# A change to a kernel

A Trainium2 kernel in Tile for eight cores. Each change is traced through the code before it is run; then its result is given, and at the end why.

## The inputs

From the reference program:

~~~python
kernel_name = 'mk_adaln_d1_jaxref_r8_06623f'
~~~

The reference program's inputs, by name, type and shape, before any split over the cores:

~~~text
L0_attn_x: bfloat16 [1, 1024, 256]
L0_attn_norm_w: bfloat16 [256]
L0_attn_wq: bfloat16 [2048, 256]
L0_attn_wk: bfloat16 [2048, 256]
L0_attn_wv: bfloat16 [2048, 256]
L0_attn_wo: bfloat16 [256, 2048]
L0_attn_qA: bfloat16 [16, 256]
L0_attn_qB: bfloat16 [2048, 16]
L0_attn_kA: bfloat16 [16, 256]
L0_attn_kB: bfloat16 [2048, 16]
L0_attn_vA: bfloat16 [16, 256]
L0_attn_vB: bfloat16 [2048, 16]
L0_attn_oA: bfloat16 [16, 2048]
L0_attn_oB: bfloat16 [256, 16]
L0_ffn_gate_w: bfloat16 [8, 256]
L0_ffn_w1: bfloat16 [8, 256, 176]
L0_ffn_w3: bfloat16 [8, 256, 176]
L0_ffn_w2: bfloat16 [8, 176, 256]
L0_ffn_sw1: bfloat16 [256, 352]
L0_ffn_sw3: bfloat16 [256, 352]
L0_ffn_sw2: bfloat16 [352, 256]
L0_c: bfloat16 [1, 256]
L0_wmod: bfloat16 [256, 1536]
~~~

## The kernel

This version passes the check below.

~~~python
import math
import ml_dtypes
import numpy as np
from concourse import bass, mybir
dt = mybir.dt
BF = dt.bfloat16
HF = dt.float16
F32 = dt.float32
ALU = mybir.AluOpType
AF = mybir.ActivationFunctionType
AX = mybir.AxisListType
ALL = ("core_a", "core_b", "hbm")
L = 1024
NT = 8
D = 256
NE, I, SI = 8, 176, 352
EI = NE * I
FI = EI + SI
NCH = 14
NWARM = 15
def input_shard_spec():
    return {
        "L0_attn_x": (None, ALL, None),
        "L0_attn_wq": (ALL, None),
        "L0_attn_wk": (ALL, None),
        "L0_attn_wv": (ALL, None),
        "L0_attn_wo": (None, ALL),
        "L0_attn_qB": (ALL, None),
        "L0_attn_kB": (ALL, None),
        "L0_attn_vB": (ALL, None),
        "L0_attn_oA": (None, ALL),
    }
def _tables():
    theta = (1.0 / 10000.0 ** (np.arange(64, dtype=np.float32) / 64)).astype(np.float32)
    ang = (np.arange(L, dtype=np.float32)[None, :] * theta[:, None]).astype(np.float32)
    rope = np.stack([np.cos(ang), np.sin(ang), -np.sin(ang)], 1)
    rope = np.concatenate([rope, rope], 0)
    p = (np.arange(128) % 64)[:, None]
    c = np.arange(128)[None, :]
    mask = np.where((c <= p + 64) & (c >= p + 1), 0.0, -1e30)
    mask0 = np.where(c >= 64, mask, -1e30)
    b = ml_dtypes.bfloat16
    small = np.concatenate([np.eye(128), mask, mask0], 1).astype(b)
    small = np.concatenate([small.view(np.uint16), np.eye(128).astype(np.float16).view(np.uint16)], 1).view(b)
    sel = np.repeat(np.eye(NE), I, axis=1)
    return rope.astype(np.float16), small, sel.astype(b)
def kernel(tc, ins, outs):
    nc = tc.nc
    out = outs[0]
    g = {k.replace("L0_", "").replace("attn_", "").replace("ffn_", ""): v for k, v in ins.items()}
    rope_np, small_np, sel_np = _tables()
    rope_d = nc.inline_tensor(rope_np, name="rope_tab")
    small_d = nc.inline_tensor(small_np, name="small_tab")
    sel_d = nc.inline_tensor(sel_np, name="sel_tab")
    groups = [list(range(8))]
    from contextlib import ExitStack
    with ExitStack() as st:
        cp = st.enter_context(tc.sbuf_pool(name="cp", bufs=1))
        wk2 = st.enter_context(tc.sbuf_pool(name="wk2", bufs=2))
        wk3 = st.enter_context(tc.sbuf_pool(name="wk3", bufs=3))
        pst = ExitStack()
        ps = pst.enter_context(tc.psum_pool(name="ps", bufs=1))
        def bank(nm):
            return ps.tile([128, 512], F32, name=nm)
        def pair(k):
            return ps.tile([128, 2, 512], F32, name=f"s{k}")
        man = ExitStack()
        man.enter_context(tc.manual_schedule())
        xt = cp.tile([128, D], BF, name="xt")
        ct = cp.tile([128, 2], BF, name="ct")
        wmv = g["wmod"].rearrange("(p k) n -> p k n", k=2)
        wmA = cp.tile([128, 2, 512], BF, name="wmA")
        small = cp.tile([128, 512], BF, name="small")
        ident = small[:, 0:128]
        masks = small[:, 128:384]
        ident16 = small[:, 384:512].bitcast(HF)
        wqkv = cp.tile([128, 3, 2, 256], BF, name="wqkv")
        la = cp.tile([16, 4, 256], BF, name="la")
        lb = cp.tile([128, 8, 16], BF, name="lb")
        nw = cp.tile([128, 2], BF, name="nw")
        wo = cp.tile([128, 2, 256], BF, name="wo")
        wmG = cp.tile([128, 2, 256], BF, name="wmG")
        wmB = cp.tile([128, 2, 768], BF, name="wmB")
        rope = cp.tile([128, 3, L], HF, name="rope")
        gw = cp.tile([8, 256], BF, name="gw")
        sel = cp.tile([128, EI], BF, name="sel")
        gates = cp.tile([128, 128], BF, name="gates")
        w1 = cp.tile([128, 2, FI], BF, name="w1")
        w3 = cp.tile([128, 2, FI], BF, name="w3")
        w2 = cp.tile([128, NCH, 256], BF, name="w2")
        v_al = cp.tile([128, NT, 256], HF, name="v_al")
        v_sh = cp.tile([128, NT, 256], HF, name="v_sh")
        kr = cp.tile([128, 2, 64 + L], HF, name="kr")
        mhalf = cp.tile([128, 1], F32, name="mhalf")
        warm = cp.tile([128, 256], BF, name="warm")
        scr = cp.tile([128, 2], F32, name="scr")
        def ld_w(eng, i, nm):
            eng.dma_start(out=wqkv[:, i], in_=g[nm].rearrange("(h p) i -> p h i", p=128))
        def ld_la(eng, i, nm):
            eng.dma_start(out=la[:, i, :], in_=g[nm][:, :])
        def ld_lb(eng, i, nm):
            eng.dma_start(out=lb[:, 2 * i : 2 * i + 2, :], in_=g[nm].rearrange("(h p) r -> p h r", p=128))
        nc.vector.memset(warm[:].bitcast(F32), 0.0)
        nc.vector.memset(sel[:].bitcast(F32), 0.0)
        nc.gpsimd.memset(mhalf[:], -0.5)
        nc.scalar.dma_start(out=ct[:], in_=g["c"][0].rearrange("(p k) -> p k", k=2))
        nc.sync.dma_start(out=xt[:], in_=g["x"][0])
        nc.sync.dma_start(out=wmA[:], in_=wmv[:, :, 0:512])
        nc.scalar.activation(scr[:, 0:1], mhalf[:], AF.Tanh)
        nc.sync.dma_start(out=small[:], in_=small_d[:, :])
        ld_lb(nc.gpsimd, 0, "qB")
        ld_lb(nc.gpsimd, 1, "kB")
        ld_la(nc.gpsimd, 0, "qA")
        ld_la(nc.gpsimd, 1, "kA")
        ld_w(nc.sync, 0, "wq")
        ld_w(nc.sync, 1, "wk")
        ld_w(nc.sync, 2, "wv")
        nc.sync.dma_start(out=wmG[:], in_=wmv[:, :, 512:768])
        nc.sync.dma_start(out=wo[:], in_=g["wo"].rearrange("(o p) d -> p o d", p=128))
        ld_lb(nc.sync, 3, "oB")
        ld_la(nc.sync, 3, "oA")
        rope_v = rope_d[:, :, :]
        nc.sync.dma_start(out=rope[:, :, 0:512], in_=rope_v[:, :, 0:512])
        h2all = cp.tile([128, 8, 256], HF, name="h2all")
        ag = ExitStack()
        cc = ag.enter_context(tc.collective(replica_groups=groups, shared_outs=[h2all[:]], sems=1))
        nc.vector.memset(v_sh[0:64, 0, :].bitcast(F32), 0.0)
        nc.vector.memset(kr[:, :, 0:64].bitcast(F32), 0.0)
        nc.vector.memset(gates[:].bitcast(F32), 0.0)
        wps = bank("q1")
        wpx = [wps]
        def warm_pe(n):
            for _ in range(n):
                nc.tensor.matmul(wpx[0][:, 0:256], lhsT=warm[:, 0:128], rhs=warm[:, 0:256], start=True, stop=True)
        warm_pe(NWARM)
        def ln_stats(src, nm):
            bs = cp.tile([128, 6], F32, name="bs" + nm)
            nc.vector.bn_stats(bs[:], src)
            mv = cp.tile([128, 2], F32, name="mv" + nm)
            nc.vector.bn_aggr(mv[:], bs[:])
            rs = cp.tile([128, 1], F32, name="rs" + nm)
            nc.gpsimd.tensor_scalar(rs[:], mv[:, 1:2], 1e-5, None, ALU.add)
            nc.gpsimd.tensor_tensor(rs[:], rs[:], mhalf[:], ALU.pow)
            return mv, rs
        mv1, rs1 = ln_stats(xt[:], "1")
        nc.gpsimd.dma_start(out=nw[:], in_=g["norm_w"].rearrange("(c p) -> p c", p=128), allow_slow_non_contiguous=True)
        ld_lb(nc.gpsimd, 2, "vB")
        ld_la(nc.gpsimd, 2, "vA")
        th = cp.tile([128, 2], F32, name="th")
        nc.scalar.activation(th[:], ct[:], AF.Tanh, scale=0.5)
        u32 = cp.tile([128, 2], F32, name="u32")
        nc.vector.scalar_tensor_tensor(u32[:], th[:], 1.0, ct[:], ALU.add, ALU.mult)
        u = cp.tile([128, 2, 2], BF, name="u")
        nc.vector.tensor_scalar(u[:, 0, :], u32[:], 0.5, None, ALU.mult)
        ub = cp.tile([128, 4, 128], BF, name="ub")
        nc.vector.tensor_copy(ub[:, 0:2], u[:, 0, :].unsqueeze(2).to_broadcast([128, 2, 128]))
        sx = [bank("x0"), bank("x1")]
        m_ca, m_sa = bank("q0")[:, 0:256], sx[1][:, 0:256]
        for m, off in ((m_ca, 256), (m_sa, 0)):
            for k in range(2):
                nc.tensor.matmul(m, lhsT=ub[:, k, :], rhs=wmA[:, k, off : off + 256], start=k == 0, stop=k == 1)
        xn1 = cp.tile([128, D], F32, name="xn1")
        nc.vector.tensor_scalar(xn1[:], xt[:], mv1[:, 0:1], rs1[:], ALU.subtract, ALU.mult)
        h1a = cp.tile([128, D], F32, name="h1a")
        nc.vector.scalar_tensor_tensor(h1a[:], m_ca, 1.0, xn1[:], ALU.add, ALU.mult)
        h1h = cp.tile([128, D], HF, name="h1h")
        nc.vector.tensor_tensor(h1h[:], h1a[:], m_sa, ALU.add)
        sq = cp.tile([128, D], F32, name="sq")
        ss = cp.tile([128, 1], F32, name="ss")
        nc.scalar.activation(sq[:], h1h[:], AF.Square, scale=1.0 / math.sqrt(D), accum_out=ss[:])
        sp0, sp1 = pair(0), pair(1)
        lbp = sx[0][0:16, :].bitcast(BF).rearrange("p (s d) -> p s d", s=8)
        lbt = cp.tile([16, 8, 128], HF, name="lbt")
        nws = cp.tile([128, 2, 2], F32, name="nws")
        wT = cp.tile([128, 2, 4, 128], HF, name="wT")
        wps2 = [t[:, 0, :].rearrange("p (m d) -> p m d", m=4) for t in (sp0, sp1)]
        def wslots():
            for i in (1, 0):
                for c in range(2):
                    wpv = wps2[c][:, 2 * i : 2 * i + 2, :].rearrange("p a (h d) -> p a h d", h=2)
                    for h in range(2):
                        yield i, c, h, wpv[:, :, h, :]
        for i, c, h, ov in wslots():
            nc.tensor.matmul(ov, lhsT=wqkv[:, i, h, 128 * c : 128 * c + 128], rhs=ident.rearrange("p (a d) -> p a d", a=2), start=i == 1 and h == 0, stop=False)
        for z in range(4):
            nc.tensor.transpose(lbp[:, z, :], lb[:, z, :], ident)
        nc.scalar.activation(lbt[:, 0:4], lbp[:, 0:4], AF.Copy, scale=1.0 / 16)
        wvp = sp0[:, 1, :].rearrange("p (c f) -> p c f", c=2)
        wop = sp1[:, 1, :].rearrange("p (h o f) -> p h o f", h=2, o=2)
        for c in range(2):
            for h in range(2):
                nc.tensor.matmul(wvp[:, c, 128 * h : 128 * h + 128], lhsT=wqkv[:, 2, h, 128 * c : 128 * c + 128], rhs=ident, start=c == 0 and h == 0, stop=False)
        for h in range(2):
            for o in range(2):
                nc.tensor.matmul(wop[:, h, o, :], lhsT=wo[:, o, 128 * h : 128 * h + 128], rhs=ident, start=h == 0 and o == 0, stop=False)
        wpx[0] = sx[1][:, 256:512]
        warm_pe(7)
        rr = cp.tile([128, 1], F32, name="rr")
        nc.gpsimd.tensor_scalar(rr[:], ss[:], 1e-6, None, ALU.add)
        nc.gpsimd.tensor_tensor(rr[:], rr[:], mhalf[:], ALU.pow)
        diag = cp.tile([128, 128], HF, name="diag")
        nc.vector.tensor_scalar(nws[:, :, 0], nw[:], 1.0 / math.sqrt(128.0), None, ALU.mult)
        nc.vector.tensor_copy(nws[:, :, 1], nw[:])
        nc.vector.tensor_scalar(diag[:], ident16, rr[:], None, ALU.mult)
        h2p = [bank(f"q{c}")[:, 0:128] for c in range(2)]
        mine = cp.tile([128, 256], HF, name="mine")
        for c in range(2):
            nc.tensor.matmul(h2p[c], lhsT=h1h[:, 128 * c : 128 * c + 128], rhs=diag[:], start=True, stop=True)
        for i, c, h, ov in wslots():
            nc.tensor.matmul(ov, lhsT=la[:, i, 128 * c : 128 * c + 128], rhs=lbt[:, 2 * i + h, :].rearrange("p (a d) -> p a d", a=2), start=False, stop=i == 0 and h == 1)
        nc.vector.tensor_copy(mine[:, 0:128], h2p[0])
        nc.scalar.copy(mine[:, 128:256], h2p[1])
        (r1,) = cc.sems
        cc.remote_dma_broadcast_einops(h2all[:], mine[:], remote_sem=r1, repeat="R p f -> S p R f")
        cc.wait_inc(r1, 16, acquire=[h2all[:]])
        ag.close()
        nc.vector.scalar_tensor_tensor(u[:, 1, :], u32[:], 0.5, u[:, 0, :], ALU.mult, ALU.subtract)
        nc.vector.tensor_copy(ub[:, 2:4], u[:, 1, :].unsqueeze(2).to_broadcast([128, 2, 128]))
        for z in range(4, 8):
            nc.tensor.transpose(lbp[:, z, :], lb[:, z, :], ident)
        nc.scalar.activation(wT[:, 0, 2:4, :], wps2[0][:, 2:4, :], AF.Copy, scale=nws[:, 0, 1:2])
        nc.vector.tensor_scalar(wT[:, 1, 2:4, :], wps2[1][:, 2:4, :], nws[:, 1, 1:2], None, ALU.mult)
        nc.scalar.activation(lbt[:, 4:8], lbp[:, 4:8], AF.Copy, scale=1.0 / 16)
        nc.vector.tensor_scalar(wT[:, 1, 0:2, :], wps2[1][:, 0:2, :], nws[:, 1, 0:1], None, ALU.mult)
        nc.scalar.activation(wT[:, 0, 0:2, :], wps2[0][:, 0:2, :], AF.Copy, scale=nws[:, 0, 0:1])
        gt = cp.tile([128, 2, 256], F32, name="gt")
        ga2 = cp.tile([128, 2, 256], F32, name="ga2")
        m_g0 = bank("q0")[:, 0:256]
        for q in range(4):
            nc.tensor.matmul(m_g0, lhsT=ub[:, q, :], rhs=wmG[:, q % 2, :], start=q == 0, stop=q == 3)
        ag_i = nc.vector.tensor_scalar(gt[:, 0], m_g0, 0.0, 2.0, ALU.is_ge, ALU.mult)
        nc.vector.tensor_scalar(gt[:, 0], gt[:, 0], -1.0, None, ALU.add)
        nc.vector.tensor_tensor(ga2[:, 0], gt[:, 0], m_g0, ALU.mult)
        ga = ga2[:, 0]
        nc.vector.scalar_tensor_tensor(ga, ga, 0.25, gt[:, 0], ALU.max, ALU.mult)
        wvT = cp.tile([128, 2, 256], HF, name="wvT")
        woT = cp.tile([128, 2, 256], HF, name="woT")
        for c in range(2):
            for h in range(2):
                nc.tensor.matmul(wvp[:, c, 128 * h : 128 * h + 128], lhsT=la[:, 2, 128 * c : 128 * c + 128], rhs=lbt[:, 4 + h, :], start=False, stop=c == 1 and h == 1)
        for h in range(2):
            for o in range(2):
                nc.tensor.matmul(wop[:, h, o, :], lhsT=la[:, 3, 128 * h : 128 * h + 128], rhs=lbt[:, 6 + o, :], start=False, stop=h == 1 and o == 1)
        for c in range(2):
            nc.scalar.activation(wvT[:, c, :], wvp[:, c, :], AF.Copy, scale=nws[:, c, 1:2])
        for h in range(2):
            nc.vector.tensor_tensor(woT[:, h, :], wop[:, h].rearrange("p o f -> p (o f)"), ga, ALU.mult)
        h1 = cp.tile([128, D], F32, name="h1")
        nc.vector.tensor_tensor(h1[:], h1a[:], m_sa, ALU.add)
        part = cp.tile([128, NT, 256], HF, name="part")
        T = 256
        NG = L // T
        warm16 = warm[:].bitcast(HF)
        G = {}
        J = {}
        def qk_mm(gi, i):
            qk = bank(f"q{i}")[:].rearrange("p (m t) -> p m t", m=2)
            for m in range(2):
                for c in range(2):
                    nc.tensor.matmul(
                        qk[:, m, :].rearrange("p (r t) -> p r t", t=128),
                        lhsT=wT[:, c, 2 * i + m, :], rhs=h2all[:, 2 * gi : 2 * gi + 2, 128 * c : 128 * c + 128],
                        start=c == 0, stop=c == 1)
            G["p", gi, i] = qk
        def qk_out(gi, i):
            b = wk3.tile([128, 2, T], HF, name=f"qkb{i}")
            nc.scalar.copy(b[:], G["p", gi, i])
            G[gi, i] = b
        def rope_cos(gi, i):
            ts = slice(gi * T, gi * T + T)
            t1 = wk3.tile([128, 2, T], HF, name=f"t1{i}")
            cos = rope[:, 0, ts].unsqueeze(1).to_broadcast([128, 2, T])
            nc.vector.tensor_tensor(t1[:], G[gi, i][:], cos, ALU.mult)
            G["c", gi, i] = t1
        def rope_sin(gi, i, fast=False):
            ts = slice(gi * T, gi * T + T)
            t1 = G["c", gi, i]
            t2 = wk3.tile([128, 2, T], HF, name=f"t2{i}")
            (nc.vector if i or fast else nc.gpsimd).tensor_tensor(t2[:], G[gi, i][:], rope[:, 1:3, ts], ALU.mult)
            if i:
                for a in range(2):
                    eng = nc.vector if fast and a == 0 else nc.gpsimd
                    eng.tensor_tensor(kr[:, a, 64 + gi * T : 64 + gi * T + T], t1[:, a, :], t2[:, 1 - a, :], ALU.add)
            else:
                G[gi] = (t1, t2)
        def v_mm(j0, dst):
            for k in range(2):
                for c in range(2):
                    nc.tensor.matmul(dst[:, 256 * k : 256 * k + 256], lhsT=h2all[:, j0 + k, 128 * c : 128 * c + 128], rhs=wvT[:, c, :], start=c == 0, stop=c == 1)
        def v_out(j0, n, src, eng):
            eng(v_al[:, j0 : j0 + n, :].rearrange("p j f -> p (j f)"), src)
        def v_shift(hf):
            j0 = 4 * hf
            n = 4 if hf == 0 else 3
            nc.sync.dma_start(out=v_sh[64:128, j0 : j0 + 4, :], in_=v_al[0:64, j0 : j0 + 4, :])
            nc.sync.dma_start(out=v_sh[0:64, j0 + 1 : j0 + 1 + n, :], in_=v_al[64:128, j0 : j0 + n, :])
        def scores(j):
            t1, t2 = G[j // 2]
            s = pair(j % 2)
            J[j] = dict(s=s)
            for ph in range(5):
                for sb in range(2):
                    for h in range(2):
                        hs = slice(64 * h, 64 * h + 64)
                        o = s[64 * sb : 64 * sb + 64, h, 0:128]
                        if ph == 0:
                            mk = 128 if (j == 0 and sb == 0) else 0
                            nc.tensor.matmul(o, lhsT=ident[hs, 64 * h : 64 * h + 64], rhs=masks[hs, mk : mk + 128], start=True, stop=False)
                            continue
                        trig, a = divmod(ph - 1, 2)
                        kc = 128 * j + 64 * sb
                        nc.tensor.matmul(
                            o, lhsT=(t1, t2)[trig][hs, a, 128 * (j % 2) + 64 * sb : 128 * (j % 2) + 64 * sb + 64],
                            rhs=kr[hs, a if trig == 0 else 1 - a, kc : kc + 128], start=False, stop=ph == 4)
        def row_max(j):
            J[j]["nm"] = nm = wk3.tile([128, 2], F32, name="nm")
            nc.vector.tensor_reduce(nm[:], J[j]["s"][:, :, 0:128], AX.X, ALU.max, negate=True)
        def exps(j):
            d = J[j]
            d["pb"] = wk3.tile([128, 2, 128], HF, name="pb")
            d["ls"] = wk3.tile([128, 2], F32, name="ls")
            for h in range(2):
                nc.scalar.activation(d["pb"][:, h, :], d["s"][:, h, 0:128], AF.Exp, bias=d["nm"][:, h : h + 1], accum_out=d["ls"][:, h : h + 1])
        def norm(j):
            d = J[j]
            rl = wk3.tile([128, 2], F32, name="rl")
            nc.vector.reciprocal(rl[:], d["ls"][:])
            for h in range(2):
                nc.vector.tensor_scalar(d["pb"][:, h, :], d["pb"][:, h, :], rl[:, h : h + 1], None, ALU.mult)
        def transp(j):
            d = J[j]
            d["x"] = bank(f"x{j % 2}")
            d["pT"] = d["x"][:, 256:384].bitcast(HF).rearrange("p (h q) -> p h q", h=2)
            for h in range(2):
                nc.tensor.transpose(d["pT"][:, h, :], d["pb"][:, h, :], ident16)
        def transp_out(j):
            d = J[j]
            d["pTs"] = wk3.tile([128, 2, 128], HF, name="pTs")
            nc.vector.tensor_copy(d["pTs"][:], d["pT"])
        def pv(j, nd):
            d = J[j]
            d["oT"] = oT = d["x"][:, 0:256].rearrange("p (h q) -> p h q", h=2)
            for h in range(2):
                for sb in range(2):
                    nc.tensor.matmul(oT[:, h, 64 * sb : 64 * sb + 64], lhsT=(v_sh, v_al)[sb][:, j, 128 * h : 128 * h + 128],
                                     rhs=d["pTs"][:, h, 64 * sb : 64 * sb + 64], start=True, stop=True)
            for _ in range(nd):
                nc.tensor.matmul(d["x"][:, 384:512], lhsT=d["pTs"][:, 0, :], rhs=warm16[:, 0:128], start=True, stop=True)
        def pv_out(j):
            d = J[j]
            d["oTs"] = wk3.tile([128, 2, 128], HF, name="oTs")
            nc.scalar.copy(d["oTs"][:], d["oT"])
        def wo_mm(j):
            d = J[j]
            for h in range(2):
                nc.tensor.matmul(d["x"][:, 0:256], lhsT=d["oTs"][:, h, :], rhs=woT[:, h, :], start=h == 0, stop=h == 1)
        def wo_out(j):
            nc.scalar.copy(part[:, j, :], J[j]["x"][:, 0:256])
        rl_i = nc.sync.dma_start(out=rope[:, :, 512:L], in_=rope_v[:, :, 512:L])
        tc.add_manual_dep(rl_i.ins, ag_i.ins.name, mybir.DependencyInfo(mybir.DependencyClass.Sync, mybir.DependencyReason.DATA), reason="behind the all-gather")
        nc.sync.dma_start(out=wmB[:], in_=wmv[:, :, 768:1536])
        nc.sync.dma_start(out=gw[:], in_=g["gate_w"][:, :])
        nc.sync.dma_start(out=sel[0:8, :], in_=sel_d[:, :])
        late = []
        for wt, sh in ((w1, "sw1"), (w3, "sw3")):
            late.append((wt[:, :, EI:FI], g[sh].rearrange("(p c) i -> p c i", c=2)))
        for e0 in (0, 4):
            if e0:
                late.append((w2[:, 11:13, :], g["sw2"][0:256, :].rearrange("(k p) o -> p k o", p=128)))
                late.append((w2[0:96, 13, :], g["sw2"][256:352, :]))
                w2v = g["w2"].rearrange("e i o -> (e i) o").rearrange("(k p) o -> p k o", p=128)
                late.append((w2[:, 0:6, :], w2v[:, 0:6]))
                late.append((w2[:, 6:11, :], w2v[:, 6:11]))
            for wt, ex in ((w1, "w1"), (w3, "w3")):
                for c in range(2):
                    late.append((
                        wt[:, c, e0 * I : (e0 + 4) * I].rearrange("p (e i) -> p e i", e=4),
                        g[ex].rearrange("e (p c) i -> p c e i", c=2)[:, c, e0 : e0 + 4],
                    ))
        def load(n):
            for _ in range(n):
                if late:
                    o, i = late.pop(0)
                    nc.sync.dma_start(out=o, in_=i)
        qk_mm(0, 1)
        qk_mm(0, 0)
        qk_out(0, 1)
        qk_out(0, 0)
        rope_cos(0, 1)
        rope_sin(0, 1, True)
        vp0 = [bank("x0"), bank("x1")]
        for b in range(2):
            v_mm(2 * b, vp0[b])
            v_out(2 * b, 2, vp0[b][:], nc.scalar.copy)
        v_shift(0)
        load(3)
        rope_cos(0, 0)
        rope_sin(0, 0, True)
        qk_mm(1, 1)
        scores(0)
        qk_out(1, 1)
        qk_mm(1, 0)
        row_max(0)
        vp1 = [bank("x0"), bank("x1")]
        for b in range(2):
            v_mm(4 + 2 * b, vp1[b])
        rope_cos(1, 1)
        rope_sin(1, 1)
        sbc = cp.tile([128, 4], F32, name="sbc")
        gwT = cp.tile([128, 2, 8], F32, name="gwT")
        gbh = cp.tile([128, 256], HF, name="gbh")
        w2g = cp.tile([128, NCH, 256], HF, name="w2g")
        xg = cp.tile([128, D], F32, name="xg")
        xgs = cp.tile([128, 2, D], HF, name="xgs")
        id32 = cp.tile([128, 128], F32, name="id32")
        def fold_gb(eng, a, b, rows=128):
            eng.tensor_tensor(w2g[0:rows, a:b, :], w2[0:rows, a:b, :], gbh[0:rows].unsqueeze(1).to_broadcast([rows, b - a, 256]), ALU.mult)
        mg = cp.tile([128, 256], F32, name="mg")
        def side(j):
            if j == 4:
                m_g = bank("q0")[:, 0:256]
                wg = wmB[:, :, 512:768]
                for q in range(4):
                    nc.tensor.matmul(m_g, lhsT=ub[:, q, :], rhs=wg[:, q % 2, :], start=q == 0, stop=q == 3)
                nc.vector.tensor_copy(mg[:], m_g)
                e, a, b = nc.gpsimd, gt[:, 1], ga2[:, 1]
                e.tensor_scalar(a, mg[:], 0.0, 2.0, ALU.is_ge, ALU.mult)
                e.tensor_scalar(a, a, -1.0, None, ALU.add)
                e.tensor_tensor(b, a, mg[:], ALU.mult)
                e.tensor_scalar(b, b, 0.25, None, ALU.max)
                e.tensor_tensor(gbh[:], b, a, ALU.mult)
                e.tensor_tensor(xg[:], h1[:], ga, ALU.mult)
                e.tensor_tensor(xg[:], xg[:], xt[:], ALU.add)
                e.tensor_copy(id32[:], ident)
            elif j == 5:
                m_b = bank("q1")
                for i, off in enumerate((0, 256)):
                    wmb = wmB[:, :, off : off + 256].rearrange("p k (m c) -> p k c m", c=2)
                    for c in range(2):
                        for q in range(4):
                            nc.tensor.matmul(
                                m_b[:, 2 * i + c : 2 * i + c + 1], lhsT=wmb[:, q % 2, c, :], rhs=u[:, q // 2, q % 2 : q % 2 + 1],
                                start=q == 0, stop=q == 3)
                nc.vector.tensor_copy(sbc[:, 0:2], m_b[:, 0:2])
                nc.vector.tensor_scalar(sbc[:, 2:4], m_b[:, 2:4], 1.0, None, ALU.add)
            elif j == 6:
                gwp = bank("q1")[:, 0:16].rearrange("p (c e) -> p c e", c=2)
                gwv = gw[:].rearrange("e (m c) -> e c m", c=2)
                for c in range(2):
                    nc.tensor.matmul(gwp[:, c, :], lhsT=gwv[:, c, :], rhs=small[0:8, 0:8], start=True, stop=True)
                nc.vector.tensor_copy(gwT[:], gwp)
        jobs = {-1: (2, 1), 0: (2, 0), 1: (3, 1), 2: (3, 0)}
        qk_mm(*jobs[-1])
        for j in range(NT + 2):
            if j + 1 < NT:
                scores(j + 1)
            if 1 <= j <= NT:
                transp(j - 1)
            if j < NT:
                exps(j)
            if j == 0:
                qk_out(1, 0)
                v_out(4, 2, vp1[0][:], nc.scalar.copy)
            if j in jobs:
                qk_mm(*jobs[j])
            if j - 1 in jobs:
                qk_out(*jobs[j - 1])
            if j >= 2:
                wo_mm(j - 2)
                wo_out(j - 2)
            if j == 0:
                v_out(6, 2, vp1[1][:], nc.vector.tensor_copy)
                v_shift(1)
                load(99)
                rope_cos(1, 0)
                rope_sin(1, 0)
            if j + 1 < NT:
                row_max(j + 1)
            if 1 <= j <= NT:
                transp_out(j - 1)
                pv(j - 1, 0 if j in jobs else 2)
                pv_out(j - 1)
            if j - 2 in jobs:
                rope_cos(*jobs[j - 2])
                rope_sin(*jobs[j - 2])
            if j < NT:
                norm(j)
            side(j)
        recv = cp.tile([128, 8, 256], HF, name="recv")
        with tc.collective(replica_groups=groups, shared_outs=[recv[:]], sems=1) as cc:
            (r1,) = cc.sems
            cc.remote_dma_broadcast_einops(recv[:], part[:], remote_sem=r1, rearrange="R p S f -> S p R f")
            cc.wait_inc(r1, 16, acquire=[recv[:]])
        pst.close()
        pm = st.enter_context(tc.psum_pool(name="pm", bufs=1))
        def pb1(k):
            return pm.tile([128, 512], F32, name=f"b{k}")
        nc.scalar.activation(scr[:, 1:2], part[:, 7, 255:256], AF.Silu)
        nc.vector.tensor_copy(xgs[:, 0], xg[:])
        nc.vector.tensor_tensor(xgs[:, 1], xg[:], xgs[:, 0], ALU.subtract)
        fold_gb(nc.vector, 0, 6)
        fold_gb(nc.vector, 6, 11)
        wpx[0] = pb1(7)
        warm_pe(10)
        so = pb1(0)[:, 0:256]
        for q in range(2):
            nc.tensor.matmul(so, lhsT=ident16, rhs=xgs[:, q, :], start=q == 0, stop=False)
        for r in range(8):
            nc.tensor.matmul(so, lhsT=ident16, rhs=recv[:, r, :], start=False, stop=r == 7)
        mv2, rs2 = ln_stats(so, "2")
        fold_gb(nc.gpsimd, 11, 13)
        fold_gb(nc.gpsimd, 13, 14, 96)
        x1 = cp.tile([128, D], F32, name="x1")
        nc.scalar.copy(x1[:], so)
        xn = cp.tile([128, D], F32, name="xn")
        nc.vector.tensor_scalar(xn[:], so, mv2[:, 0:1], rs2[:], ALU.subtract, ALU.mult)
        warm_pe(4)
        y = [pb1(5)[:, 0:128], pb1(6)[:, 0:128]]
        for k in range(2):
            nc.tensor.matmul(y[k], lhsT=id32[:], rhs=x1[:, 128 * k : 128 * k + 128], start=True, stop=False)
        warm_pe(7)
        xnp = [pb1(1 + c)[:, 0:128] for c in range(2)]
        for c in range(2):
            nc.tensor.transpose(xnp[c], xn[:].rearrange("p (m c) -> p c m", c=2)[:, c, :], id32[:])
        hT32 = cp.tile([128, 2, 128], F32, name="hT32")
        hTb = cp.tile([128, 2, 128], BF, name="hTb")
        def mod_t(dst, c, act):
            if act:
                nc.scalar.activation(dst[:, c, :], xnp[c], AF.Identity, bias=sbc[:, c : c + 1], scale=sbc[:, 2 + c : 3 + c])
            else:
                nc.vector.tensor_scalar(dst[:, c, :], xnp[c], sbc[:, 2 + c : 3 + c], sbc[:, c : c + 1], ALU.mult, ALU.add)
        mod_t(hTb, 0, True)
        mod_t(hTb, 1, False)
        mod_t(hT32, 0, False)
        mod_t(hT32, 1, True)
        hid = cp.tile([128, NCH, 128], BF, name="hid")
        order = [[11, 12, 13], [0, 1, 2, 3], [4, 5, 6, 7], [8, 9, 10]]
        def cw(ch):
            return min(128, FI - 128 * ch)
        def up(chs, w, b):
            dst = pb1((3, 0)[b] if w is w1 else (4, 2)[b])[:].rearrange("p (k t) -> p k t", k=4)
            for k, ch in enumerate(chs):
                for c in range(2):
                    nc.tensor.matmul(dst[0 : cw(ch), k, :], lhsT=w[:, c, 128 * ch : 128 * ch + cw(ch)], rhs=hTb[:, c, :], start=c == 0, stop=c == 1)
            return dst
        def segs(chs):
            n = len(chs)
            return [(0, n, 128)] if chs[-1] != 13 else [(0, n - 1, 128), (n - 1, n, 96)]
        def silu(chs, hp):
            sh = wk2.tile([128, 4, 128], BF, name="sh")
            for a, b, pn in segs(chs):
                nc.scalar.activation(sh[0:pn, a:b, :], hp[0:pn, a:b, :], AF.Silu)
            return sh
        wbs = cp.tile([128, 11, 128], BF, name="wbs")
        def bcast(chs):
            n = len(chs)
            wb = pb1(7 if chs[0] != 4 else 1)[:].rearrange("p (k t) -> p k t", k=4)
            for k, ch in enumerate(chs):
                nc.tensor.matmul(wb[:, k, :], lhsT=sel[:, 128 * ch : 128 * ch + 128], rhs=gT[:], start=True, stop=True)
            nc.scalar.copy(wbs[:, chs[0] : chs[0] + n, :], wb[:, 0:n, :])
        def glu(chs, sh, gp, eng=nc.vector):
            n = len(chs)
            if chs[0] >= 11:
                for a, b, pn in segs(chs):
                    nc.vector.tensor_tensor(hid[0:pn, chs[0] + a : chs[0] + b, :], sh[0:pn, a:b, :], gp[0:pn, a:b, :], ALU.mult)
                return
            hg = wk2.tile([128, 4, 128], BF, name="hg")
            nc.vector.tensor_tensor(hg[:, 0:n, :], sh[:, 0:n, :], gp[:, 0:n, :], ALU.mult)
            eng.tensor_tensor(hid[:, chs[0] : chs[0] + n, :], hg[:, 0:n, :], wbs[:, chs[0] : chs[0] + n, :], ALU.mult)
        def down(chs):
            for ch in chs:
                for k in range(2):
                    nc.tensor.matmul(y[k], lhsT=hid[0 : cw(ch), ch, :], rhs=w2g[0 : cw(ch), ch, 128 * k : 128 * k + 128], start=False, stop=ch == 10)
        hp0 = up(order[0], w1, 0)
        sh0 = silu(order[0], hp0)
        lg = pb1(1)[:, 0:8]
        for c in range(2):
            nc.tensor.matmul(lg, lhsT=hT32[:, c, :], rhs=gwT[:, c, :], start=c == 0, stop=c == 1)
        gp0 = up(order[0], w3, 0)
        v8 = cp.tile([128, 8], F32, name="v8")
        nc.vector.max(v8[:], lg)
        dv = cp.tile([128, 1], F32, name="dv")
        nc.vector.tensor_tensor(dv[:], v8[:, 0:1], v8[:, 1:2], ALU.subtract)
        tg = cp.tile([128, 1], F32, name="tg")
        nc.scalar.activation(tg[:], dv[:], AF.Tanh, scale=0.5)
        q1 = cp.tile([128, 8], F32, name="q1")
        nc.vector.tensor_scalar(q1[:], lg, v8[:, 0:1], -0.5, ALU.is_ge, ALU.add)
        m2 = cp.tile([128, 8], F32, name="m2")
        nc.vector.tensor_scalar(m2[:], lg, v8[:, 1:2], None, ALU.is_ge)
        g1 = cp.tile([128, 8], F32, name="g1")
        nc.vector.tensor_scalar(g1[:], q1[:], tg[:], 0.5, ALU.mult, ALU.add)
        nc.vector.tensor_tensor(gates[:, 0:8], g1[:], m2[:], ALU.mult)
        hp1 = up(order[1], w1, 1)
        sh1 = silu(order[1], hp1)
        gp1 = up(order[1], w3, 1)
        gTp = pb1(1)[:, 0:64].bitcast(BF)
        nc.tensor.transpose(gTp, gates[:], ident)
        gT = cp.tile([128, 128], BF, name="gT")
        nc.vector.tensor_copy(gT[:], gTp)
        glu(order[0], sh0, gp0)
        bcast(order[1])
        bcast(order[2])
        hp2 = up(order[2], w1, 0)
        sh2 = silu(order[2], hp2)
        glu(order[1], sh1, gp1, nc.gpsimd)
        gp2 = up(order[2], w3, 0)
        bcast(order[3])
        hp3 = up(order[3], w1, 1)
        sh3 = silu(order[3], hp3)
        glu(order[2], sh2, gp2)
        gp3 = up(order[3], w3, 1)
        down(order[0])
        glu(order[3], sh3, gp3)
        down(order[2])
        down(order[1])
        down(order[3])
        ob = cp.tile([128, D], BF, name="ob")
        nc.vector.tensor_copy(ob[:, 0:128], y[0])
        nc.scalar.copy(ob[:, 128:256], y[1])
        oall = cp.tile([128, 8, 256], BF, name="oall")
        ov = out[0].rearrange("(r p) f -> p r f", p=128)
        with tc.collective(replica_groups=groups, shared_outs=[oall[:]], sems=2) as cc:
            halves = [slice(0, 64), slice(64, 128)]
            for r1, hs in zip(cc.sems, halves):
                cc.remote_dma_broadcast_einops(oall[hs], ob[hs], remote_sem=r1, repeat="R p f -> S p R f")
            for r1, hs in zip(cc.sems, halves):
                cc.wait_inc(r1, 16, acquire=[oall[hs]])
                nc.sync.dma_start(out=ov[hs], in_=oall[hs])
        man.close()
~~~

## The check

Each version is built for the chip and then run in the instruction-level simulator with its race detector on. The run must end, and the outputs must be finite and agree with the reference within bounds. A version can fail by a data race, a semaphore race, a deadlock, NaN or inf, wrong values, a read of memory that it has not written, or a refusal by the build. The simulator fills memory that was never written with NaN and refuses most reads of bytes that still belong to an earlier tile. Tile gives a tile its slot at its first write; tiles of one tag take their slots in the order in which the code first writes them, while other ready work may be reordered; a deadlock over slots is found when the kernel is built.

## Change 1, to the kernel above

~~~diff
--- before.py
+++ after.py
@@ -228,11 +228,12 @@
         m_g0 = bank("q0")[:, 0:256]
         for q in range(4):
             nc.tensor.matmul(m_g0, lhsT=ub[:, q, :], rhs=wmG[:, q % 2, :], start=q == 0, stop=q == 3)
-        ag_i = nc.vector.tensor_scalar(gt[:, 0], m_g0, 0.0, 2.0, ALU.is_ge, ALU.mult)
-        nc.vector.tensor_scalar(gt[:, 0], gt[:, 0], -1.0, None, ALU.add)
-        nc.vector.tensor_tensor(ga2[:, 0], gt[:, 0], m_g0, ALU.mult)
+        h1 = cp.tile([128, D], F32, name="h1")
+        ag_i = nc.vector.tensor_tensor(h1[:], h1a[:], m_sa, ALU.add)
+        nc.vector.tensor_scalar(gt[:, 0], m_g0, 0.0, 0.5, ALU.is_ge, ALU.subtract)
         ga = ga2[:, 0]
-        nc.vector.scalar_tensor_tensor(ga, ga, 0.25, gt[:, 0], ALU.max, ALU.mult)
+        nc.vector.scalar_tensor_tensor(ga, m_g0, 4.0, gt[:, 0], ALU.mult, ALU.mult)
+        nc.vector.scalar_tensor_tensor(ga, ga, 0.5, gt[:, 0], ALU.max, ALU.mult)
         wvT = cp.tile([128, 2, 256], HF, name="wvT")
         woT = cp.tile([128, 2, 256], HF, name="woT")
         for c in range(2):
@@ -245,8 +246,6 @@
             nc.scalar.activation(wvT[:, c, :], wvp[:, c, :], AF.Copy, scale=nws[:, c, 1:2])
         for h in range(2):
             nc.vector.tensor_tensor(woT[:, h, :], wop[:, h].rearrange("p o f -> p (o f)"), ga, ALU.mult)
-        h1 = cp.tile([128, D], F32, name="h1")
-        nc.vector.tensor_tensor(h1[:], h1a[:], m_sa, ALU.add)
         part = cp.tile([128, NT, 256], HF, name="part")
         T = 256
         NG = L // T
@@ -276,7 +275,7 @@
             ts = slice(gi * T, gi * T + T)
             t1 = G["c", gi, i]
             t2 = wk3.tile([128, 2, T], HF, name=f"t2{i}")
-            (nc.vector if i or fast else nc.gpsimd).tensor_tensor(t2[:], G[gi, i][:], rope[:, 1:3, ts], ALU.mult)
+            nc.vector.tensor_tensor(t2[:], G[gi, i][:], rope[:, 1:3, ts], ALU.mult)
             if i:
                 for a in range(2):
                     eng = nc.vector if fast and a == 0 else nc.gpsimd
@@ -329,23 +328,21 @@
                 nc.vector.tensor_scalar(d["pb"][:, h, :], d["pb"][:, h, :], rl[:, h : h + 1], None, ALU.mult)
         def transp(j):
             d = J[j]
-            d["x"] = bank(f"x{j % 2}")
-            d["pT"] = d["x"][:, 256:384].bitcast(HF).rearrange("p (h q) -> p h q", h=2)
+            d["pT"] = d["s"][:, 0, 256:384].bitcast(HF).rearrange("p (h q) -> p h q", h=2)
             for h in range(2):
                 nc.tensor.transpose(d["pT"][:, h, :], d["pb"][:, h, :], ident16)
         def transp_out(j):
             d = J[j]
             d["pTs"] = wk3.tile([128, 2, 128], HF, name="pTs")
             nc.vector.tensor_copy(d["pTs"][:], d["pT"])
-        def pv(j, nd):
+        def pv(j):
             d = J[j]
+            d["x"] = bank(f"x{j % 2}")
             d["oT"] = oT = d["x"][:, 0:256].rearrange("p (h q) -> p h q", h=2)
             for h in range(2):
                 for sb in range(2):
                     nc.tensor.matmul(oT[:, h, 64 * sb : 64 * sb + 64], lhsT=(v_sh, v_al)[sb][:, j, 128 * h : 128 * h + 128],
                                      rhs=d["pTs"][:, h, 64 * sb : 64 * sb + 64], start=True, stop=True)
-            for _ in range(nd):
-                nc.tensor.matmul(d["x"][:, 384:512], lhsT=d["pTs"][:, 0, :], rhs=warm16[:, 0:128], start=True, stop=True)
         def pv_out(j):
             d = J[j]
             d["oTs"] = wk3.tile([128, 2, 128], HF, name="oTs")
@@ -353,9 +350,9 @@
         def wo_mm(j):
             d = J[j]
             for h in range(2):
-                nc.tensor.matmul(d["x"][:, 0:256], lhsT=d["oTs"][:, h, :], rhs=woT[:, h, :], start=h == 0, stop=h == 1)
+                nc.tensor.matmul(d["x"][:, 256:512], lhsT=d["oTs"][:, h, :], rhs=woT[:, h, :], start=h == 0, stop=h == 1)
         def wo_out(j):
-            nc.scalar.copy(part[:, j, :], J[j]["x"][:, 0:256])
+            nc.scalar.copy(part[:, j, :], J[j]["x"][:, 256:512])
         rl_i = nc.sync.dma_start(out=rope[:, :, 512:L], in_=rope_v[:, :, 512:L])
         tc.add_manual_dep(rl_i.ins, ag_i.ins.name, mybir.DependencyInfo(mybir.DependencyClass.Sync, mybir.DependencyReason.DATA), reason="behind the all-gather")
         nc.sync.dma_start(out=wmB[:], in_=wmv[:, :, 768:1536])
@@ -417,22 +414,21 @@
             eng.tensor_tensor(w2g[0:rows, a:b, :], w2[0:rows, a:b, :], gbh[0:rows].unsqueeze(1).to_broadcast([rows, b - a, 256]), ALU.mult)
         mg = cp.tile([128, 256], F32, name="mg")
         def side(j):
-            if j == 4:
+            if j == 3:
                 m_g = bank("q0")[:, 0:256]
                 wg = wmB[:, :, 512:768]
                 for q in range(4):
                     nc.tensor.matmul(m_g, lhsT=ub[:, q, :], rhs=wg[:, q % 2, :], start=q == 0, stop=q == 3)
                 nc.vector.tensor_copy(mg[:], m_g)
                 e, a, b = nc.gpsimd, gt[:, 1], ga2[:, 1]
-                e.tensor_scalar(a, mg[:], 0.0, 2.0, ALU.is_ge, ALU.mult)
-                e.tensor_scalar(a, a, -1.0, None, ALU.add)
+                e.tensor_scalar(a, mg[:], 0.0, 0.5, ALU.is_ge, ALU.subtract)
                 e.tensor_tensor(b, a, mg[:], ALU.mult)
-                e.tensor_scalar(b, b, 0.25, None, ALU.max)
+                e.tensor_scalar(b, b, 0.125, 4.0, ALU.max, ALU.mult)
                 e.tensor_tensor(gbh[:], b, a, ALU.mult)
                 e.tensor_tensor(xg[:], h1[:], ga, ALU.mult)
                 e.tensor_tensor(xg[:], xg[:], xt[:], ALU.add)
                 e.tensor_copy(id32[:], ident)
-            elif j == 5:
+            elif j == 4:
                 m_b = bank("q1")
                 for i, off in enumerate((0, 256)):
                     wmb = wmB[:, :, off : off + 256].rearrange("p k (m c) -> p k c m", c=2)
@@ -443,7 +439,7 @@
                                 start=q == 0, stop=q == 3)
                 nc.vector.tensor_copy(sbc[:, 0:2], m_b[:, 0:2])
                 nc.vector.tensor_scalar(sbc[:, 2:4], m_b[:, 2:4], 1.0, None, ALU.add)
-            elif j == 6:
+            elif j == 5:
                 gwp = bank("q1")[:, 0:16].rearrange("p (c e) -> p c e", c=2)
                 gwv = gw[:].rearrange("e (m c) -> e c m", c=2)
                 for c in range(2):
@@ -451,7 +447,7 @@
                 nc.vector.tensor_copy(gwT[:], gwp)
         jobs = {-1: (2, 1), 0: (2, 0), 1: (3, 1), 2: (3, 0)}
         qk_mm(*jobs[-1])
-        for j in range(NT + 2):
+        for j in range(NT + 3):
             if j + 1 < NT:
                 scores(j + 1)
             if 1 <= j <= NT:
@@ -465,21 +461,22 @@
                 qk_mm(*jobs[j])
             if j - 1 in jobs:
                 qk_out(*jobs[j - 1])
-            if j >= 2:
-                wo_mm(j - 2)
-                wo_out(j - 2)
             if j == 0:
                 v_out(6, 2, vp1[1][:], nc.vector.tensor_copy)
                 v_shift(1)
                 load(99)
                 rope_cos(1, 0)
                 rope_sin(1, 0)
+            if 2 <= j <= NT + 1:
+                pv(j - 2)
+                pv_out(j - 2)
+            if j >= 3:
+                wo_mm(j - 3)
+                wo_out(j - 3)
             if j + 1 < NT:
                 row_max(j + 1)
             if 1 <= j <= NT:
                 transp_out(j - 1)
-                pv(j - 1, 0 if j in jobs else 2)
-                pv_out(j - 1)
             if j - 2 in jobs:
                 rope_cos(*jobs[j - 2])
                 rope_sin(*jobs[j - 2])
~~~

### Trace

1. Hunks in the diff's order.
 - `h1` moves up, reading `h1a` and `m_sa` (bank x1). It becomes `ag_i`. The gate `ga` is computed with ±0.5 in `gt[:, 0]`, and `m_g0` (bank q0) is read twice.
 - The old `h1` lines are removed.
 - `rope_sin` puts every `t2` product on VectorE.
 - `transp` writes `pT` into `d["s"][:, 0, 256:384]` (tags s0/s1) instead of bank x0/x1. `pv` takes the x bank itself and loses its filler matmuls.
 - `wo_mm`/`wo_out` use columns 256:512 of the x bank.
 - `side` runs at j = 3, 4, 5 instead of 4, 5, 6, and its gate arithmetic changes.
 - The main loop runs to `NT + 3`. `pv` moves to j-2 and `wo_mm` to j-3.

2. First gate. For m >= 0, `gt` = 1 - 0.5 = 0.5; otherwise it is -0.5. Then `ga` = 4·m·gt = 2|m|, and max(2|m|, 0.5)·(±0.5) = ±max(|m|, 0.25). The old form gave ±1·max(|m|, 0.25), the same value. `scalar_tensor_tensor(ga, m_g0, 4.0, gt[:, 0], ...)` has one PSUM input and one SBUF input, which the Trainium skill's PSUM page allows (at most one PSUM tensor input on VectorE). Both start at partition 0.

3. Early `h1`. `m_sa` is written by the pre-gather matmuls with `off` 0, and the same operands already feed `h1h`. `wpx[0] = sx[1][:, 256:512]` is in the same bank, but disjoint columns, and `warm_pe(7)` is ordered by Tile's bank tracking. The next owner of tag x1 is `vp0`, whose first write comes later in the code than this read. `ag_i` is still a VectorE instruction created before `rl_i`, so the manual edge points backwards. The edge now marks an earlier moment, but `rope[:, :, 512:L]` depends on no gathered data. This closes.

4. `rope_sin` on VectorE. The inputs are `G[gi, i][:]` and `rope[:, 1:3, ts]`, both SBUF fp16 starting at partition 0, with an output in SBUF. Legal; only the engine changes.

5. Second gate on GpSimd. `a` = ±0.5, `b` = 0.5|m|, then max(b, 0.125)·4 = max(2|m|, 0.5), and times `a` this gives ±max(|m|, 0.25). `mg`, `gt[:, 1]` and `ga2[:, 1]` are all SBUF, so no GpSimd operand is in PSUM. Values agree.

6. `side` one trip earlier. At j = 3 it takes `bank("q0")`. The last q0 tile before it is `qk_mm(3, 0)`, issued at j = 2, and `qk_out(3, 0)` runs at j = 3 before `side(3)`. `side(4)` takes q1; the last job there, (3, 1), was issued at j = 1 and copied out at j = 2. `wmB` and `gw` are loaded by DMAs issued before the loop. This closes.

7. Loop counts. j runs 0..10. `transp(j-1)` for j = 1..8 covers 0..7. `pv(j-2)` for j = 2..9 covers 0..7. `wo_mm(j-3)` for j = 3..10 covers 0..7. All eight tiles of `part` are written before `recv`.

8. x banks. At j = 2, `pv(0)` takes x0, after `vp1[0]` was copied out at j = 0. At j = 3, `pv(1)` takes x1 and then `wo_mm(0)` writes x0 columns 256:512. At j = 4, `pv(2)` takes x0 again, after `wo_out(0)` in the code. Every old x tile has its last access before the new tile's first write. `wo_mm` with `start` clears written-bits of the bank, but `oT` is a finished result. This closes.

9. wk3 rotation. `pTs` of j-1 is made on trip j after `pv(j-2)`, and read by `pv(j-1)` on trip j+1. At most two live with three slots. `pb` of j-1 is read by `transp` on trip j, one after its creation. `oTs` is made on trip j and read on trip j+1. This closes.

10. Does the new home of `pT` overlap live data within its tile? `pair(k)` is `[128, 2, 512]` F32, so index 0 is a whole bank. Scores use columns 0:128 and `pT` uses 256:384 (128 words, 256 fp16). A transpose clears written-bits of the bank, but the score accumulation of that tile ended with `stop=ph == 4`, and the maximum and exponentials have been read before `pb` exists. Inside one tile it is sound.

11. Does the s tile still own its slot when `transp` writes it? The pool is `tc.psum_pool(name="ps", bufs=1)`, so each of s0 and s1 has one slot. The order in the body is:
 - `if j + 1 < NT: scores(j + 1)`
 - `if 1 <= j <= NT: transp(j - 1)`
 
 j+1 and j-1 have the same parity. Trips:
 - Before the loop: `scores(0)` first writes the s0 tile A.
 - j = 0: `scores(1)` writes the s1 tile. `transp` is skipped. `exps(0)` reads A.
 - j = 1: `scores(2)` calls `pair(0)` and first-writes tile B with tag s0. Then `transp(0)` writes `J[0]["s"]`, that is, A. Later `transp_out(0)` reads A on VectorE.
 
 Before the change, the last access of A was `exps(0)` on trip 0, so A was free when `scores(2)` was reached. Now A has a TensorE write and a VectorE read after B's first write in code order.

12. Could something break that order? A tile is released only after all its accessors, so A's release waits on `transp(0)` and `transp_out(0)`. B's first matmul waits for A's slot. `tc.manual_schedule()` is entered before all this code, so TensorE takes `scores(2)` ahead of `transp(0)`. `transp(0)` sits behind `scores(2)`, and `scores(2)` waits for `transp(0)`: a cycle. Moving B to another slot is impossible with `bufs=1`. Even if other ready work were moved, the written order of the two pieces is what the printed code asks for, and nothing printed lifts `transp(j - 1)` above `scores(j + 1)`.

13. The same cycle would recur at j = 2 (s1: `scores(3)` against `transp(1)`) and on through j = 6 (`scores(7)` against `transp(5)`). At j = 7 and 8 there is no new `scores`, so the last two would be free. The first meeting is j = 1, independent of data or timing.

14. Ranking. The arithmetic, x banks, wk3 slots and trip counts all close. The single fault is the slot cycle on tag s0 between `scores(2)` and `transp(0)`. It arises while slots are given out at build, before the simulator could meet overwritten scores or a stale read. The forecast is a deadlock over slots, found by the build.

Verdict before the run: it deadlocks (chance of passing: 3 in 100).

### Result

The version deadlocked.

~~~text
concourse.bass_interp.DeadlockException: Deadlock detected!
Tile s0_472 (needed by I-473, InstMatmult from kernel.py::307) is waiting for a slot of tag 's0' (without tag= or offset=, a tile's tag is its name) of pool 'ps' (bufs=1); all of that tag's slots are held by s0_354.
If the tiles on a line above must be live at the same time, raise bufs= for their tag or give some of them another tag.
Core 0, ins I-474, InstMatmult from kernel.py::307 deadlocked waiting for instruction I-473, InstMatmult from kernel.py::307 to start in instruction I-474
Core 0, ins I-475, InstMatmult from kernel.py::307 deadlocked waiting for instruction I-473, InstMatmult from kernel.py::307 to start in instruction I-475
Core 0, ins I-477, InstMatmult from kernel.py::311 deadlocked waiting for instruction I-473, InstMatmult from kernel.py::307 to start in instruction I-477
Core 0, ins I-477, InstMatmult from kernel.py::311 deadlocked waiting for instruction I-475, InstMatmult from kernel.py::307 to start in instruction I-477
Core 0, ins I-477, InstMatmult from kernel.py::311 deadlocked waiting for instruction I-474, InstMatmult from kernels/tile_own_5
~~~

## Trying a fix

Steps 11 and 12 found it: s0_472, needed by I-473, is the tile of `scores(2)`, and holder s0_354 is that of `scores(0)`. With a new score tile in each `scores` and one slot for its tag, both `transp(j - 1)` and its reader `transp_out(j - 1)` must precede `scores(j + 1)`; moving only the first leaves VectorE stuck at `row_max(j + 1)`.

~~~diff
--- before.py
+++ after.py
@@ -449,8 +449,9 @@
         qk_mm(*jobs[-1])
         for j in range(NT + 3):
+            if 1 <= j <= NT:
+                transp(j - 1)
+                transp_out(j - 1)
             if j + 1 < NT:
                 scores(j + 1)
-            if 1 <= j <= NT:
-                transp(j - 1)
             if j < NT:
                 exps(j)
@@ -476,6 +477,4 @@
             if j + 1 < NT:
                 row_max(j + 1)
-            if 1 <= j <= NT:
-                transp_out(j - 1)
             if j - 2 in jobs:
                 rope_cos(*jobs[j - 2])
~~~

Every access of an s tile now stands before the next first write of its tag, so no engine's order can close a cycle there. `pTs` of j-1 is made before `pv(j - 2)` reads its own, which leaves two live tiles in three slots. The x banks and `side` keep their order. A second fault in the untested gates or in the shared x bank could still show, but the trace closes both, so the risk is small. Chance of passing: 91 in 100.

The patched version passed the check.

The run confirms the reordered loop for the check; the patched version was not run on a chip. The patch cures the fault and keeps `pT` in the score tile. In the passing kernel `scores(j + 1)` did not have to wait for the transpose and copy of j-1; in the patch, with `pT` in the score tile, it does. The message prints no trip, so tying its two tiles to `scores(2)` and `scores(0)` is inferred from the code. The try's "must precede" is stricter than its own reason for `transp_out(j - 1)`: that reason asks only that it stand before `row_max(j + 1)` in VectorE's order. No run tested that placement, nor the patch with `transp` moved and `transp_out` left where it was.

## Why change 1 failed

The deciding rule is that a tag here has as many slots as its pool's `bufs`, and when all of them are held a tile's first write waits until a slot is released. It comes from the message and the check's text. In the passing kernel `pT` lay in bank x0/x1, so the last use of a score tile was `exps(j - 1)`, one trip before `scores(j + 1)` took the slot.

On a chip. The build stops while the instructions are being ordered, so no program exists and nothing reaches a chip.

The trace in hindsight. The forecast was right, for the right cause; steps 11 and 12 decided it. Recounted, the trips j = 0 to 10 and the recurrences up to j = 6 agree with the code.

Step 12 leaned on TensorE keeping the written order under `tc.manual_schedule()`, whose behaviour is not printed; the reported deadlock agrees with it. The gate arithmetic, x banks, `wk3` rotation and earlier `side` trips were not put to the test by the failing build, but the patched version keeps them, except that `pTs` of j-1 is made before `pv(j - 2)`, and passed.

To carry over. When a change moves a later result into an earlier tile, find the tile's new last access on each engine, and the first write that needs its slot (with `bufs=1`, that of the tag's next tile). No access of the old tile may stand, in its own engine's order, behind that first write or behind anything that waits for it.
